# A change to a kernel

A Trainium2 kernel in Tile for eight cores. Each change is traced through the code before it is run; then its result is given, and at the end why.

## The inputs

The reference program's inputs, by name, type and shape, before any split over the cores:

~~~text
L0_attn_a_x: bfloat16 [8, 512, 256]
L0_attn_a_W_q: bfloat16 [256, 256]
L0_attn_a_W_k: bfloat16 [256, 256]
L0_attn_a_W_v: bfloat16 [256, 256]
L0_attn_b_q_w: bfloat16 [16, 64, 256]
L0_attn_b_q_b: bfloat16 [16, 1, 64]
L0_attn_b_k_w: bfloat16 [16, 64, 256]
L0_attn_b_k_b: bfloat16 [16, 1, 64]
L0_attn_b_v_w: bfloat16 [16, 64, 256]
L0_attn_b_v_b: bfloat16 [16, 1, 64]
L0_attn_b_l_w: bfloat16 [256, 1024]
L0_attn_b_l_b: bfloat16 [1, 256]
L0_ffn_W_r: bfloat16 [256, 256]
L0_ffn_W_k: bfloat16 [256, 256]
L0_ffn_W_v: bfloat16 [256, 256]
L0_ffn_mu_r: bfloat16 [256]
L0_ffn_mu_k: bfloat16 [256]
~~~

## The kernel

This version passes the check below.

~~~python
from contextlib import ExitStack
from concourse import bass, mybir
from concourse.masks import make_identity
from concourse.replica_groups import get_dma_mask_from_physical, logical_to_physical_core_id
BF = mybir.dt.bfloat16
F32 = mybir.dt.float32
AF = mybir.ActivationFunctionType
OP = mybir.AluOpType
AX = mybir.AxisListType
ET = mybir.EngineType
CORES = ("core_a", "core_b", "hbm")
L_MIN, L_MAX = 1e-20, 1e30
def input_shard_spec():
    return {"L0_attn_a_x": (CORES, None, None)}
def kernel(tc, ins, outs):
    nc = tc.nc
    out = outs[0]
    x_in = ins["L0_attn_a_x"]
    with tc.sbuf_pool(name="const", bufs=1) as cst, tc.sbuf_pool(name="rot", bufs=3) as rot, \
            tc.psum_pool(name="ps", bufs=1) as ps, tc.sbuf_pool(name="attn", bufs=2) as at, \
            tc.manual_schedule(engines={ET.PE, ET.Activation, ET.DVE, ET.Pool}):
        def bank(shape, dtype, name):
            return ps.tile(shape, dtype, name=name, tag="s", bufs=4)
        def bank2(shape, dtype, name):
            return ps.tile(shape, dtype, name=name, tag="pp", bufs=2)
        pid = nc.sync.partition_id()
        x_sb = cst.tile([128, 4, 256], BF, name="x_sb")
        xr = x_in[0].rearrange("(t p) d -> p t d", p=128)
        nc.sync.dma_start(out=x_sb[:, 0:2, :], in_=xr[:, 0:2, :])
        nc.scalar.dma_start(out=x_sb[:, 2:4, :], in_=xr[:, 2:4, :])
        nat = {}
        def load_nat(key, eng):
            t = cst.tile([128, 2, 256], BF, name="nat_" + key)
            eng.dma_start(out=t[:], in_=ins["L0_attn_a_W_" + key].rearrange("(c p) d -> p c d", p=128))
            nat[key] = t
        load_nat("k", nc.sync)
        load_nat("v", nc.scalar)
        load_nat("q", nc.sync)
        small = cst.tile([20, 128], BF, name="small")
        nc.sync.dma_start(out=small[16:18, :], in_=ins["L0_ffn_mu_r"].rearrange("(c p) -> c p", p=128))
        nc.sync.dma_start(out=small[18:20, :], in_=ins["L0_ffn_mu_k"].rearrange("(c p) -> c p", p=128))
        nc.sync.dma_start(out=small[0:8, :], in_=ins["L0_attn_b_q_b"].rearrange("(c h) o p -> c (h o p)", h=2))
        nc.sync.dma_start(out=small[8:16, :], in_=ins["L0_attn_b_k_b"].rearrange("(c h) o p -> c (h o p)", h=2))
        raw = {}
        for key in ("k", "r", "v"):
            raw[key] = cst.tile([128, 2, 256], BF, name="raw_" + key)
            for dc in range(2):
                nc.sync.dma_start(out=raw[key][:, dc, :], in_=ins["L0_ffn_W_" + key][:, dc * 128 : dc * 128 + 128], transpose=True)
        WB = {k: cst.tile([128, 2, 1024], BF, name="wb_" + k) for k in ("q", "k", "v")}
        for w in ("q", "k", "v"):
            for dc in range(2):
                src = ins["L0_attn_b_%s_w" % w].rearrange("h p d -> (h p) d")
                nc.sync.dma_start(out=WB[w][:, dc, :], in_=src[:, dc * 128 : dc * 128 + 128], transpose=True)
        vb_bc = cst.tile([128, 1024], BF, name="vb_bc")
        lb_bc = cst.tile([128, 256], BF, name="lb_bc")
        nc.sync.dma_start(out=lb_bc[:], in_=ins["L0_attn_b_l_b"].rearrange("o n -> (o n)").partition_broadcast(128))
        nc.sync.dma_start(out=vb_bc[:], in_=ins["L0_attn_b_v_b"].rearrange("h o p -> (o h p)").partition_broadcast(128))
        LWT = cst.tile([128, 8, 256], BF, name="lwt")
        for c in range(8):
            nc.sync.dma_start(out=LWT[:, c, :], in_=ins["L0_attn_b_l_w"][:, c * 128 : c * 128 + 128], transpose=True)
        warm = cst.tile([128, 1], F32, name="warm")
        nhalf = cst.tile([128, 8], F32, name="nhalf")
        nc.vector.memset(nhalf[:], -0.5)
        nc.scalar.activation(out=warm[:], in_=nhalf[:, 0:1], func=AF.Exp)
        zeros = cst.tile([128, 512], BF, name="zeros")
        nc.vector.memset(zeros[:], 0.0)
        ident = cst.tile([128, 128], BF, name="ident")
        make_identity(nc, ident[:])
        accs = [ps.tile([128, 2, 256], F32, name="acc%d" % i) for i in range(2)]
        def acc(t):
            return accs[t // 2][:, t % 2, :]
        def keep_warm(n):
            for _ in range(n):
                nc.tensor.matmul(accs[1][:], lhsT=zeros[:, 0:128], rhs=zeros[:], start=True, stop=True, skip_group_check=True)
        keep_warm(6)
        ones_c = cst.tile([128, 128], BF, name="ones_c")
        nc.gpsimd.memset(ones_c[:], 1.0 / 512.0)
        every = cst.tile([128, 8, 4, 256], BF, name="every")
        x4 = cst.tile([128, 4, 256], BF, name="x4")
        WT = {k: cst.tile([128, 2, 256], BF, name="wt_" + k) for k in ("q", "k", "v", "fk", "fr", "fv", "fk2", "fr2")}
        smallT = cst.tile([128, 20], F32, name="smallT")
        omu = cst.tile([128, 4], F32, name="omu")
        xT2 = cst.tile([128, 2, 513], BF, name="xT2")
        xT4 = cst.tile([128, 2, 513], BF, name="xT4")
        nc.gpsimd.memset(xT2[:, :, 0:1], 0.0)
        nc.gpsimd.memset(xT4[:, :, 0:1], 0.0)
        class LN:
            def __init__(self, src, xT, off, t0, n, tag):
                self.src, self.xT, self.off, self.t0, self.n, self.tag = src, xT, off, t0, n, "%s%d" % (tag, t0)
                self.st = cst.tile([128, n, 6], F32, name="st" + self.tag)
                self.mv = cst.tile([128, n, 2], F32, name="mv" + self.tag)
                self.rs = cst.tile([128, n], F32, name="rs" + self.tag)
                self.ve = cst.tile([128, n], F32, name="ve" + self.tag)
                self.xn = cst.tile([128, n, 256], BF, name="xn" + self.tag)
                self.pt = {}
            def bn(self, src=None):
                for i in range(self.n):
                    a = src(self.t0 + i) if src else self.src[:, self.t0 + i, :]
                    nc.vector.bn_stats(out=self.st[:, i, :], in_=a)
            def pow(self):
                for i in range(self.n):
                    nc.vector.bn_aggr(out=self.mv[:, i, :], in_=self.st[:, i, :])
                nc.vector.tensor_scalar(out=self.ve[:], in0=self.mv[:, :, 1], scalar1=1e-5, scalar2=None, op0=OP.add)
                nc.gpsimd.tensor_tensor(out=self.rs[:], in0=self.ve[:], in1=nhalf[:, 0 : self.n], op=OP.pow)
            def norm(self, i=None, src=None):
                for i in range(self.n) if i is None else [i]:
                    nc.vector.tensor_scalar(
                        out=self.xn[:, i, :], in0=src(self.t0 + i) if src else self.src[:, self.t0 + i, :], scalar1=self.mv[:, i, 0:1], scalar2=self.rs[:, i : i + 1],
                        op0=OP.subtract, op1=OP.mult,
                    )
            def tr(self, i, eng):
                pt = bank([128, 2, 128], BF, "pt" + self.tag)
                for dc in range(2):
                    nc.tensor.transpose(pt[:, dc, :], self.xn[:, i, dc * 128 : dc * 128 + 128], ident[:])
                c = self.off + (self.t0 + i) * 128
                if eng == "v":
                    nc.vector.tensor_copy(out=self.xT[:, :, c : c + 128], in_=pt[:])
                else:
                    nc.scalar.copy(out=self.xT[:, :, c : c + 128], in_=pt[:])
        xT1 = cst.tile([128, 2, 512], BF, name="xT1")
        a0, a1 = LN(x_sb, xT1, 0, 0, 2, "1"), LN(x_sb, xT1, 0, 2, 2, "1")
        for a in (a0, a1):
            a.bn()
            a.pow()
        a0.norm()
        a1.norm()
        for n, key in enumerate(("k", "v", "q")):
            pt = (bank, bank2, bank2)[n]([128, 2, 256], BF, "ptw")
            for ec in range(2):
                for dc in range(2):
                    nc.tensor.transpose(pt[:, dc, ec * 128 : ec * 128 + 128], nat[key][:, ec, dc * 128 : dc * 128 + 128], ident[:])
            nc.scalar.copy(out=WT[key][:], in_=pt[:])
        keep_warm(1)
        a0.tr(0, "s")
        a0.tr(1, "s")
        keep_warm(1)
        a1.tr(0, "v")
        a1.tr(1, "s")
        ss = cst.tile([128, 2, 4], F32, name="ss")
        ssc = cst.tile([128, 2, 4], F32, name="ssc")
        rn = cst.tile([128, 2, 4], F32, name="rn")
        kv = cst.tile([128, 4, 256], BF, name="kv")
        pg = acc(0)
        PR, PQ = {}, {}
        def a_mm(key):
            for p in range(2):
                two = (bank2 if key == "q" else bank)([128, 2, 256], F32, "p" + key)
                PR[key, p] = two
                for i in range(2):
                    t = 2 * p + i
                    for dc in range(2):
                        nc.tensor.matmul(two[:, i, :], lhsT=xT1[:, dc, t * 128 : t * 128 + 128], rhs=WT[key][:, dc, :], start=dc == 0 and i == 0, stop=dc == 1, skip_group_check=True)
                    PQ[key, t] = two[:, i, :]
        vsb = cst.tile([128, 4, 256], BF, name="vsb")
        def a_sq(j, t):
            junk = rot.tile([128, 256], BF, name="junk")
            nc.scalar.activation(out=junk[:], in_=PQ["kq"[j], t], func=AF.Square, accum_out=ss[:, j, t : t + 1])
        def a_pow(j, t):
            nc.vector.tensor_scalar(out=ssc[:, j, t : t + 2], in0=ss[:, j, t : t + 2], scalar1=1e-24, scalar2=None, op0=OP.max)
            nc.gpsimd.tensor_tensor(out=rn[:, j, t : t + 2], in0=ssc[:, j, t : t + 2], in1=nhalf[:, 0:2], op=OP.pow)
        def a_kv(t):
            nc.vector.scalar_tensor_tensor(out=kv[:, t, :], in0=PQ["k", t], scalar=rn[:, 0, t : t + 1], in1=vsb[:, t, :], op0=OP.mult, op1=OP.mult)
            nc.tensor.matmul(pg, lhsT=ones_c[:], rhs=kv[:, t, :], start=t == 0, stop=t == 3)
        def fscale(key, dc, eng=None):
            mu = 2 if key[0] == "k" else 0
            sc = omu[:, mu + dc : mu + dc + 1] if len(key) == 2 else smallT[:, 16 + mu + dc : 17 + mu + dc]
            if eng is None:
                nc.scalar.activation(out=WT["f" + key][:, dc, :], in_=raw[key[0]][:, dc, :], func=AF.Copy, scale=sc)
            else:
                eng.tensor_scalar(out=WT["f" + key][:, dc, :], in0=raw[key[0]][:, dc, :], scalar1=sc, scalar2=None, op0=OP.mult)
        a_mm("k")
        a_mm("v")
        a_mm("q")
        for t in range(4):
            a_sq(0, t)
        a_pow(0, 0)
        nc.vector.tensor_copy(out=vsb[:, 0:2, :], in_=PR["v", 0][:])
        nc.scalar.copy(out=vsb[:, 2:4, :], in_=PR["v", 1][:])
        a_pow(0, 2)
        for t in range(4):
            a_sq(1, t)
        keep_warm(3)
        a_kv(0)
        a_kv(1)
        a_pow(1, 0)
        a_kv(2)
        a_kv(3)
        a_pow(1, 2)
        QS = {}
        for t in range(2):
            QS[t] = rot.tile([128, 256], BF, name="qs", bufs=2)
            nc.vector.tensor_scalar(out=QS[t][:], in0=PQ["q", t], scalar1=rn[:, 1, t : t + 1], scalar2=None, op0=OP.mult)
        pts = bank([128, 20], BF, "pts")
        nc.tensor.transpose(pts[:], small[:], ident[0:20, 0:20])
        gf = cst.tile([128, 256], BF, name="gf")
        nc.scalar.copy(out=gf[:], in_=pg)
        qs2 = cst.tile([128, 256], BF, name="qs2")
        nc.scalar.activation(out=qs2[:], in_=PQ["q", 2], func=AF.Copy, scale=rn[:, 1, 2:3])
        nc.scalar.copy(out=smallT[:], in_=pts[:])
        keep_warm(11)
        x1 = cst.tile([128, 4, 256], BF, name="x1")
        b0, b1 = LN(x1, xT2, 1, 0, 2, "2"), LN(x1, xT2, 1, 2, 2, "2")
        QG = {}
        def x1_mul(t):
            QG[t] = rot.tile([128, 256], BF, name="qg", bufs=4)
            if t in QS:
                nc.vector.tensor_tensor(out=QG[t][:], in0=QS[t][:], in1=gf[:], op=OP.mult)
                return
            nc.vector.scalar_tensor_tensor(out=QG[t][:], in0=PQ["q", t], scalar=rn[:, 1, t : t + 1], in1=gf[:], op0=OP.mult, op1=OP.mult)
        def x1_add(t, eng):
            eng.tensor_tensor(out=x1[:, t, :], in0=QG[t][:], in1=x_sb[:, t, :], op=OP.add)
        x1_mul(0)
        x1_mul(1)
        QG[2] = rot.tile([128, 256], BF, name="qg", bufs=4)
        nc.gpsimd.tensor_tensor(out=QG[2][:], in0=qs2[:], in1=gf[:], op=OP.mult)
        nc.gpsimd.tensor_scalar(out=omu[:], in0=smallT[:, 16:20], scalar1=-1.0, scalar2=1.0, op0=OP.mult, op1=OP.add)
        x1_add(2, nc.gpsimd)
        x1_add(0, nc.vector)
        x1_add(1, nc.vector)
        for key in ("k", "k2", "r"):
            for dc in range(2):
                fscale(key, dc)
        b0.bn()
        b0.pow()
        x1_mul(3)
        nc.vector.bn_stats(out=b1.st[:, 0, :], in_=x1[:, 2, :])
        x1_add(3, nc.vector)
        b0.norm()
        nc.vector.bn_stats(out=b1.st[:, 1, :], in_=x1[:, 3, :])
        fscale("r2", 0, nc.gpsimd)
        b1.pow()
        b1.norm()
        class FFN:
            def __init__(self, src, dst, xT, t0, n, tag):
                self.src, self.dst, self.xT, self.t0, self.n, self.tag = src, dst, xT, t0, n, "%s%d" % (tag, t0)
                self.kact = cst.tile([128, 2, n * 128], BF, name="kact" + self.tag)
                self.rl = cst.tile([128, 2, n * 128], BF, name="rl" + self.tag)
                self.th = cst.tile([128, n, 256], BF, name="th" + self.tag)
                self.y = cst.tile([128, n, 256], BF, name="y" + self.tag)
            def k(self):
                c, w_ = self.t0 * 128, self.n * 128
                for e in range(2):
                    pk = bank([128, w_], F32, "pk" + self.tag)
                    n = 0
                    for w, off in (("fk", 1), ("fk2", 0)):
                        for dc in range(2):
                            nc.tensor.matmul(pk[:], lhsT=WT[w][:, dc, e * 128 : e * 128 + 128], rhs=self.xT[:, dc, off + c : off + c + w_], start=n == 0, stop=n == 3)
                            n += 1
                    nc.scalar.activation(out=self.rl[:, e, :], in_=pk[:], func=AF.Relu)
            def sq(self):
                for e in range(2):
                    nc.vector.tensor_tensor(out=self.kact[:, e, :], in0=self.rl[:, e, :], in1=self.rl[:, e, :], op=OP.mult)
            def r(self):
                pr = bank([128, self.n, 256], F32, "pr" + self.tag)
                for i in range(self.n):
                    c = (self.t0 + i) * 128
                    n = 0
                    for w, off in (("fr", 1), ("fr2", 0)):
                        for dc in range(2):
                            nc.tensor.matmul(pr[:, i, :], lhsT=self.xT[:, dc, off + c : off + c + 128], rhs=WT[w][:, dc, :], start=n == 0 and i == 0, stop=n == 3, skip_group_check=True)
                            n += 1
                nc.scalar.activation(out=self.th[:], in_=pr[:], func=AF.Tanh, scale=0.5)
            def o(self):
                self.po = bank2([128, self.n, 256], F32, "po" + self.tag)
                for i in range(self.n):
                    for e in range(2):
                        nc.tensor.matmul(self.po[:, i, :], lhsT=self.kact[:, e, i * 128 : i * 128 + 128], rhs=WT["fv"][:, e, :], start=e == 0 and i == 0, stop=e == 1, skip_group_check=True)
            def fin1(self, i):
                t = self.t0 + i
                nc.vector.scalar_tensor_tensor(out=self.y[:, i, :], in0=self.th[:, i, :], scalar=1.0, in1=self.po[:, i, :], op0=OP.add, op1=OP.mult)
                nc.vector.tensor_tensor(out=self.dst[:, t, :], in0=self.y[:, i, :], in1=self.src[:, t, :], op=OP.add)
            def fin(self):
                for i in range(self.n):
                    nc.vector.scalar_tensor_tensor(out=self.y[:, i, :], in0=self.th[:, i, :], scalar=1.0, in1=self.po[:, i, :], op0=OP.add, op1=OP.mult)
                for i in range(self.n):
                    t = self.t0 + i
                    nc.vector.tensor_tensor(out=self.dst[:, t, :], in0=self.y[:, i, :], in1=self.src[:, t, :], op=OP.add)
        x2 = cst.tile([128, 4, 256], BF, name="x2")
        f0, f1 = FFN(x1, x2, xT2, 0, 2, "2"), FFN(x1, x2, xT2, 2, 2, "2")
        xT3 = cst.tile([128, 2, 512], BF, name="xT3")
        c0, c1 = LN(x2, xT3, 0, 0, 2, "3"), LN(x2, xT3, 0, 2, 2, "3")
        fscale("r2", 1)
        nc.scalar.mul(out=WT["fv"][:], in_=raw["v"][:], mul=0.5)
        b0.tr(0, "s")
        b0.tr(1, "s")
        keep_warm(1)
        f0.k()
        f0.sq()
        b1.tr(0, "s")
        b1.tr(1, "v")
        f0.r()
        f0.o()
        f0.fin()
        f1.k()
        f1.sq()
        f1.r()
        c0.bn()
        c0.pow()
        f1.o()
        f1.fin()
        c1.bn()
        c1.pow()
        c0.norm()
        c1.norm()
        keep_warm(9)
        c0.tr(0, "s")
        c0.tr(1, "s")
        c1.tr(0, "v")
        c1.tr(1, "s")
        KQ0 = {}
        for w in ("q", "k"):
            KQ0[w] = bank([128, 256], F32, "kq0")
            for dc in range(2):
                nc.tensor.matmul(KQ0[w][:], lhsT=WB[w][:, dc, 0:128], rhs=xT3[:, dc, 0:256], start=dc == 0, stop=dc == 1)
        x3 = cst.tile([128, 4, 256], BF, name="x3")
        vv = cst.tile([128, 8, 4, 128], BF, name="vv")
        x2b = cst.tile([128, 4, 256], BF, name="x2b")
        lsum = cst.tile([128, 8, 4, 2], F32, name="lsum")
        rinv = cst.tile([128, 8, 4, 2], F32, name="rinv")
        QT, KT, E, VS, PC, CT, PV = {}, {}, {}, {}, {}, {}, {}
        def proj(hp, w):
            pp = bank2([128, 512], F32, "pp" + w)
            for dc in range(2):
                nc.tensor.matmul(pp[:], lhsT=WB[w][:, dc, hp * 128 : hp * 128 + 128], rhs=xT3[:, dc, :], start=dc == 0, stop=dc == 1)
            d = at.tile([128, 512], BF, name=w + "T")
            b = hp + (8 if w == "k" else 0)
            nc.vector.tensor_scalar(out=d[:], in0=pp[:], scalar1=smallT[:, b : b + 1], scalar2=None, op0=OP.add)
            (QT if w == "q" else KT)[hp] = d
        def vproj(hp):
            pp = bank2([128, 4, 128], F32, "ppv")
            for t in range(4):
                for dc in range(2):
                    nc.tensor.matmul(pp[:, t, :], lhsT=xT3[:, dc, t * 128 : t * 128 + 128], rhs=WB["v"][:, dc, hp * 128 : hp * 128 + 128], start=dc == 0 and t == 0, stop=dc == 1, skip_group_check=True)
            nc.vector.tensor_tensor(
                out=vv[:, hp], in0=pp[:], in1=vb_bc[:, hp * 128 : hp * 128 + 128].unsqueeze(1).to_broadcast([128, 4, 128]), op=OP.add)
        S = {}
        def scores(g):
            hp, kb = divmod(g, 4)
            for h in range(2):
                s = bank([128, 512], F32, "sc")
                r = slice(h * 64, h * 64 + 64)
                nc.tensor.matmul(s[:], lhsT=KT[hp][r, kb * 128 : kb * 128 + 128], rhs=QT[hp][r, :], start=True, stop=True)
                S[g, h] = s
        def exps(g):
            hp, kb = divmod(g, 4)
            if kb == 0:
                E[hp] = [at.tile([128, 4, 512], BF, name="E%d" % h, bufs=3) for h in range(2)]
                VS[hp] = at.tile([128, 4, 128], BF, name="vs")
            for h in range(2):
                nc.scalar.activation(out=E[hp][h][:, kb, :], in_=S.pop((g, h))[:], func=AF.Exp, scale=0.125, accum_out=lsum[:, hp, kb, h : h + 1])
        def vscale(hp, kbs):
            k0, k1 = kbs
            nc.vector.reciprocal(out=rinv[:, hp, k0:k1, :], in_=lsum[:, hp, k0:k1, :])
            for kb in range(k0, k1):
                nc.gpsimd.tensor_tensor(
                    out=VS[hp][:, kb, :].rearrange("p (h c) -> p h c", h=2),
                    in0=vv[:, hp, kb, :].rearrange("p (h c) -> p h c", h=2),
                    in1=rinv[:, hp, kb, :].unsqueeze(2).to_broadcast([128, 2, 64]),
                    op=OP.mult,
                )
        def av(hp, kbs):
            if kbs[0] == 0:
                PC[hp] = bank2([128, 512], F32, "pc")
            for kb in range(*kbs):
                for h in range(2):
                    nc.tensor.matmul(PC[hp][h * 64 : h * 64 + 64, :], lhsT=VS[hp][:, kb, h * 64 : h * 64 + 64], rhs=E[hp][h][:, kb, :], start=kb == 0, stop=kb == 3)
        def ctx_evac(hp, split=False):
            CT[hp] = at.tile([128, 512], BF, name="cT")
            if split:
                nc.vector.tensor_copy(out=CT[hp][:, 0:256], in_=PC[hp][:, 0:256])
                nc.scalar.copy(out=CT[hp][:, 256:512], in_=PC[hp][:, 256:512])
            else:
                nc.vector.tensor_copy(out=CT[hp][:], in_=PC[hp][:])
        def outp(hp, ts):
            for t in range(*ts):
                nc.tensor.matmul(acc(t), lhsT=CT[hp][:, t * 128 : t * 128 + 128], rhs=LWT[:, hp, :], start=False, stop=hp == 7, skip_group_check=True)
        def first_kq():
            for w, D, b in (("q", QT, 0), ("k", KT, 8)):
                D[0] = at.tile([128, 512], BF, name=w + "T")
                p2 = bank2([128, 256], F32, "kq1")
                for dc in range(2):
                    nc.tensor.matmul(p2[:], lhsT=WB[w][:, dc, 0:128], rhs=xT3[:, dc, 256:512], start=dc == 0, stop=dc == 1)
                nc.scalar.activation(out=D[0][:, 0:256], in_=KQ0[w][:], func=AF.Identity, bias=smallT[:, b : b + 1])
                nc.vector.tensor_scalar(out=D[0][:, 256:512], in0=p2[:], scalar1=smallT[:, b : b + 1], scalar2=None, op0=OP.add)
        first_kq()
        for t in range(4):
            nc.gpsimd.tensor_tensor(out=x2b[:, t, :], in0=x2[:, t, :], in1=lb_bc[:], op=OP.add)
        def residual():
            for t in range(4):
                nc.tensor.matmul(acc(t), lhsT=ident[:], rhs=x2b[:, t, :], start=t % 2 == 0, stop=False, skip_group_check=True)
        ones_1 = cst.tile([128, 1], BF, name="ones_1")
        nc.gpsimd.memset(ones_1[:], 1.0)
        below = cst.tile([128, 64], F32, name="below")
        okay6 = cst.tile([128, 56], BF, name="okay6")
        okay = cst.tile([128, 9], BF, name="okay")
        flag = cst.tile([1, 1], mybir.dt.int32, name="flag")
        sums = lsum[:].rearrange("p a b c -> p (a b c)")
        def in_range(dst, c0, c1):
            nc.vector.tensor_scalar(out=below[:, c0:c1], in0=sums[:, c0:c1], scalar1=L_MAX, scalar2=None, op0=OP.is_le)
            nc.vector.scalar_tensor_tensor(out=dst, in0=sums[:, c0:c1], scalar=L_MIN, in1=below[:, c0:c1], op0=OP.is_ge, op1=OP.mult)
        P7 = []
        def av7(kbs):
            if kbs[0] == 0:
                P7.extend(bank2([128, 256], F32, "pc7") for _ in range(2))
            for kb in range(*kbs):
                for c in range(2):
                    for h in range(2):
                        nc.tensor.matmul(P7[c][h * 64 : h * 64 + 64, :], lhsT=VS[7][:, kb, h * 64 : h * 64 + 64], rhs=E[7][h][:, kb, c * 256 : c * 256 + 256], start=kb == 0, stop=kb == 3)
        pieces = ((0, 0, 128), (1, 0, 128), (2, 0, 128), (3, 0, 64), (3, 64, 128))
        stack = ExitStack()
        scores(0)
        for hp in range(7):
            g = hp * 4
            if hp >= 1:
                vscale(hp - 1, (0, 4))
            exps(g)
            proj(hp + 1, "q")
            scores(g + 1)
            exps(g + 1)
            proj(hp + 1, "k")
            vproj(hp)
            if hp == 1:
                residual()
            if hp >= 2:
                outp(hp - 2, (0, 4))
            scores(g + 2)
            scores(g + 3)
            exps(g + 2)
            exps(g + 3)
            if hp >= 1:
                av(hp - 1, (0, 4))
                ctx_evac(hp - 1)
            if hp == 4:
                cc = stack.enter_context(tc.collective(replica_groups=[list(range(8))], shared_outs=[every[:]], sems=len(pieces)))
            scores(g + 4)
        vscale(6, (0, 4))
        exps(28)
        vproj(7)
        scores(29)
        exps(29)
        in_range(okay6[:], 0, 56)
        nc.vector.tensor_reduce(out=okay[:, 8:9], in_=okay6[:], axis=AX.X, op=OP.min)
        outp(5, (0, 4))
        vscale(7, (0, 1))
        scores(30)
        exps(30)
        av(6, (0, 4))
        ctx_evac(6)
        vscale(7, (1, 2))
        scores(31)
        exps(31)
        outp(6, (0, 4))
        av7((0, 2))
        vscale(7, (2, 3))
        av7((2, 3))
        nc.vector.reciprocal(out=rinv[:, 7, 3:4, :], in_=lsum[:, 7, 3:4, :])
        nc.vector.tensor_tensor(
            out=VS[7][:, 3, :].rearrange("p (h c) -> p h c", h=2),
            in0=vv[:, 7, 3, :].rearrange("p (h c) -> p h c", h=2),
            in1=rinv[:, 7, 3, :].unsqueeze(2).to_broadcast([128, 2, 64]),
            op=OP.mult,
        )
        in_range(okay[:, 0:8], 56, 64)
        av7((3, 4))
        cnt = bank([1, 9], F32, "cnt")
        nc.tensor.matmul(cnt[:], lhsT=ones_1[:], rhs=okay[:], start=True, stop=True)
        CT[7] = at.tile([128, 512], BF, name="cT")
        for c in range(2):
            nc.scalar.copy(out=CT[7][:, c * 256 : c * 256 + 256], in_=P7[c][:])
        nc.vector.tensor_reduce(out=flag[:], in_=cnt[:], axis=AX.X, op=OP.min)
        outp(7, (0, 4))
        fv = nc.values_load(flag[0:1, 0:1])
        with tc.If(fv < 128, preferred_fallthrough_block=False):
            residual()
            fb = {w: cst.tile([128, 512], BF, name="fb_" + w) for w in ("q", "k", "c")}
            fbb = cst.tile([128, 2], F32, name="fbb")
            fe = [cst.tile([128, 4, 512], BF, name="fe%d" % h) for h in range(2)]
            fvs = cst.tile([128, 4, 128], BF, name="fvs")
            fl = cst.tile([128, 4, 2], F32, name="fl")
            fr = cst.tile([128, 4, 2], F32, name="fr")
            mx = cst.tile([128, 1], F32, name="mx")
            nmx = cst.tile([128, 1], F32, name="nmx")
            with tc.For_i(0, 8) as i:
                for n, w in enumerate(("q", "k")):
                    nc.vector.tensor_copy(out=fbb[:, n : n + 1], in_=smallT[:, bass.ds(i + 8 * n, 1)])
                    pp = bank2([128, 512], F32, "fpp")
                    for dc in range(2):
                        nc.tensor.matmul(pp[:], lhsT=WB[w][:, dc, bass.ds(i * 128, 128)], rhs=xT3[:, dc, :], start=dc == 0, stop=dc == 1)
                    nc.vector.tensor_scalar(out=fb[w][:], in0=pp[:], scalar1=fbb[:, n : n + 1], scalar2=None, op0=OP.add)
                for kb in range(4):
                    for h in range(2):
                        sc = bank([128, 512], F32, "fsc")
                        r = slice(h * 64, h * 64 + 64)
                        nc.tensor.matmul(sc[:], lhsT=fb["k"][r, kb * 128 : kb * 128 + 128], rhs=fb["q"][r, :], start=True, stop=True)
                        nc.vector.tensor_reduce(out=mx[:], in_=sc[:], axis=AX.X, op=OP.max)
                        nc.vector.tensor_scalar(out=nmx[:], in0=mx[:], scalar1=-0.125, scalar2=None, op0=OP.mult)
                        nc.scalar.activation(out=fe[h][:, kb, :], in_=sc[:], func=AF.Exp, scale=0.125, bias=nmx[:], accum_out=fl[:, kb, h : h + 1])
                nc.vector.reciprocal(out=fr[:], in_=fl[:])
                for kb in range(4):
                    nc.vector.tensor_tensor(
                        out=fvs[:, kb, :].rearrange("p (h c) -> p h c", h=2),
                        in0=vv[:, bass.ds(i, 1), kb, :].rearrange("p o (h c) -> p (o h) c", h=2),
                        in1=fr[:, kb, :].unsqueeze(2).to_broadcast([128, 2, 64]),
                        op=OP.mult,
                    )
                pc = bank2([128, 512], F32, "fpc")
                for kb in range(4):
                    for h in range(2):
                        nc.tensor.matmul(pc[h * 64 : h * 64 + 64, :], lhsT=fvs[:, kb, h * 64 : h * 64 + 64], rhs=fe[h][:, kb, :], start=kb == 0, stop=kb == 3)
                nc.vector.tensor_copy(out=fb["c"][:], in_=pc[:])
                for t in range(4):
                    nc.tensor.matmul(acc(t), lhsT=fb["c"][:, t * 128 : t * 128 + 128], rhs=LWT[:, bass.ds(i, 1), :].rearrange("p o d -> p (o d)"), start=False, stop=False, skip_group_check=True)
        spare = bank([128, 512], F32, "spare")
        def keep_warm_tail(n):
            for _ in range(n):
                nc.tensor.matmul(spare[:], lhsT=zeros[:, 0:128], rhs=zeros[:], start=True, stop=True, skip_group_check=True)
        units = ((0, 1), (1, 1), (2, 1), (3, 1))
        d = [LN(x3, xT4, 1, t0, n, "4") for t0, n in units]
        g = [FFN(x3, x4, xT4, t0, n, "4") for t0, n in units]
        keep_warm_tail(4)
        nc.scalar.copy(out=x3[:, 2:4, :], in_=accs[1][:])
        d[0].bn(acc)
        d[0].pow()
        d[1].bn(acc)
        for t in range(2):
            nc.scalar.copy(out=x3[:, t, :], in_=acc(t))
        d[1].pow()
        d[0].norm()
        d[0].tr(0, "s")
        keep_warm_tail(1)
        g[0].k()
        d[2].bn()
        d[1].norm()
        d[1].tr(0, "s")
        d[2].pow()
        d[3].bn()
        d[3].pow()
        g[0].sq()
        g[0].r()
        d[2].norm()
        d[3].norm()
        g[0].o()
        g[0].fin()
        g[1].k()
        d[2].tr(0, "s")
        g[1].r()
        g[1].sq()
        g[1].o()
        g[1].fin()
        g[2].k()
        d[3].tr(0, "s")
        g[2].r()
        g[2].sq()
        g[2].o()
        g[2].fin()
        g[3].k()
        g[3].r()
        g[3].sq()
        g[3].o()
        g[3].fin()
        for arm in tc.SwitchCoreId([ET.Pool], n=128):
            rank = arm.logical % 8
            base = arm.logical - rank
            here = arm.pa.phys
            root = logical_to_physical_core_id(base, 0)
            if rank == 0:
                cc.wait_entry_barrier(synchronizes=[every[:]])
                for j, (t, p0, p1) in enumerate(pieces):
                    total = 0
                    for r in range(1, 8):
                        total += bin(get_dma_mask_from_physical(logical_to_physical_core_id(base + r, 0), root)).count("1")
                    cc.wait_inc(cc.sems[j], total, acquire=[every[p0:p1, :, t, :]])
            else:
                for j, (t, p0, p1) in enumerate(pieces):
                    cc.remote_dma(
                        every[p0:p1, rank, t, :], x4[p0:p1, t, :],
                        remote_sem=cc.sems[j], pid=root % 8, routing_id=arm.pa.rid,
                        dma_engine_mask=get_dma_mask_from_physical(here, root))
        with tc.If(pid == 0, preferred_fallthrough_block=True):
            for j, (t, p0, p1) in enumerate(pieces):
                rows = slice(t * 128 + p0, t * 128 + p1)
                if p0 == 0:
                    nc.sync.dma_start(out=out[0, t * 128 : t * 128 + 128, :], in_=x4[:, t, :])
                nc.sync.dma_start(out=out[1:8, rows, :].rearrange("b p d -> p b d"), in_=every[p0:p1, 1:8, t, :])
        stack.close()
~~~

## The check

Each version is built for the chip and then run in the instruction-level simulator with its race detector on. The run must end, and the outputs must be finite and agree with the reference within bounds. A version can fail by a data race, a semaphore race, a deadlock, NaN or inf, wrong values, a read of memory that it has not written, or a refusal by the build. The simulator fills memory that was never written with NaN and refuses most reads of bytes that still belong to an earlier tile. Tile gives a tile its slot at its first write; tiles of one tag take their slots in the order in which the code first writes them, while other ready work may be reordered; a deadlock over slots is found when the kernel is built.

## Change 1, to the kernel above

~~~diff
--- before.py
+++ after.py
@@ -469,6 +469,22 @@
             nc.scalar.copy(out=CT[7][:, c * 256 : c * 256 + 256], in_=P7[c][:])
         nc.vector.tensor_reduce(out=flag[:], in_=cnt[:], axis=AX.X, op=OP.min)
         outp(7, (0, 4))
+        spare = bank([128, 512], F32, "spare")
+        def keep_warm_tail(n):
+            for _ in range(n):
+                nc.tensor.matmul(spare[:], lhsT=zeros[:, 0:128], rhs=zeros[:], start=True, stop=True, skip_group_check=True)
+        units = ((0, 1), (1, 1), (2, 1), (3, 1))
+        d = [LN(x3, xT4, 1, t0, n, "4") for t0, n in units]
+        g = [FFN(x3, x4, xT4, t0, n, "4") for t0, n in units]
+        def ln_start():
+            nc.scalar.copy(out=x3[:, 2:4, :], in_=accs[1][:])
+            d[0].bn(acc)
+            d[0].pow()
+            d[1].bn(acc)
+            for t in range(2):
+                nc.scalar.copy(out=x3[:, t, :], in_=acc(t))
+        keep_warm_tail(2)
+        ln_start()
         fv = nc.values_load(flag[0:1, 0:1])
         with tc.If(fv < 128, preferred_fallthrough_block=False):
             residual()
@@ -489,7 +505,7 @@
                     nc.vector.tensor_scalar(out=fb[w][:], in0=pp[:], scalar1=fbb[:, n : n + 1], scalar2=None, op0=OP.add)
                 for kb in range(4):
                     for h in range(2):
-                        sc = bank([128, 512], F32, "fsc")
+                        sc = bank2([128, 512], F32, "fsc")
                         r = slice(h * 64, h * 64 + 64)
                         nc.tensor.matmul(sc[:], lhsT=fb["k"][r, kb * 128 : kb * 128 + 128], rhs=fb["q"][r, :], start=True, stop=True)
                         nc.vector.tensor_reduce(out=mx[:], in_=sc[:], axis=AX.X, op=OP.max)
@@ -510,22 +526,10 @@
                 nc.vector.tensor_copy(out=fb["c"][:], in_=pc[:])
                 for t in range(4):
                     nc.tensor.matmul(acc(t), lhsT=fb["c"][:, t * 128 : t * 128 + 128], rhs=LWT[:, bass.ds(i, 1), :].rearrange("p o d -> p (o d)"), start=False, stop=False, skip_group_check=True)
-        spare = bank([128, 512], F32, "spare")
-        def keep_warm_tail(n):
-            for _ in range(n):
-                nc.tensor.matmul(spare[:], lhsT=zeros[:, 0:128], rhs=zeros[:], start=True, stop=True, skip_group_check=True)
-        units = ((0, 1), (1, 1), (2, 1), (3, 1))
-        d = [LN(x3, xT4, 1, t0, n, "4") for t0, n in units]
-        g = [FFN(x3, x4, xT4, t0, n, "4") for t0, n in units]
-        keep_warm_tail(4)
-        nc.scalar.copy(out=x3[:, 2:4, :], in_=accs[1][:])
-        d[0].bn(acc)
-        d[0].pow()
-        d[1].bn(acc)
-        for t in range(2):
-            nc.scalar.copy(out=x3[:, t, :], in_=acc(t))
+            ln_start()
+        keep_warm_tail(2)
+        d[0].norm()
         d[1].pow()
-        d[0].norm()
         d[0].tr(0, "s")
         keep_warm_tail(1)
         g[0].k()
~~~

### Trace

1. The hunks in order.
 - Hunk 1: `spare`, `keep_warm_tail`, `units`, `d`, `g` move ahead of `fv = nc.values_load(...)`. A new `ln_start()` holds the copies into `x3`, `d[0].bn(acc)`, `d[0].pow()`, `d[1].bn(acc)`. `keep_warm_tail(2)` and `ln_start()` then run before the `If`. Touches: tag "s" (`spare`), `accs`, `x3`, `d[0].st/mv/ve/rs`, `d[1].st`.
 - Hunk 2: `fsc` moves from tag "s" (bufs=4) to tag "pp" (bufs=2).
 - Hunk 3: the old block after the `If` goes; `ln_start()` is called as the last line of the `If` body, outside `For_i`. After the `If`: `keep_warm_tail(2)`, `d[0].norm()`, `d[1].pow()`, with the last two swapped against the old order.

2. Names before use. `x3` and `xT4` are cst tiles made before this point; `x4` is made beside `every`. `LN` and `FFN` are classes defined far above. `acc` is a function. `ln_start` makes no tile, so a second call does not repeat a tile name; the LN tiles that it writes ("st40", "mv40" and so on) come from the constructors, which run once. Names close.

3. Normal path, `fv >= 128`: do the early reads see the finished sum? `outp(7, (0, 4))` writes `acc(0..3)` with `start=False, stop=True`, on PE. `nc.scalar.copy(out=x3[:, 2:4, :], in_=accs[1][:])` and `d[0].bn(acc)` follow in program order and read the same PSUM tiles, so Tile makes RAW waits from PE. Nothing between `outp(7)` and the old position wrote `accs` on this path, so the values are the same as the old ones. `keep_warm_tail` writes `spare`, not `accs[1]`, so the sum is not overwritten by the zeros matmul.

4. Two readers of one bank: `d[1].bn(acc)` is DVE on `accs[0]`, and `nc.scalar.copy(out=x3[:, t, :], in_=acc(t))` is ACT on `accs[0]`. The Trainium skill's PSUM page says even read against read on one bank and quadrant collides. Both go through one PSUM tile, `accs[0]`, and Tile serializes any pair of accesses by two engines to the same bank of a tensor. `accs[1]` is read only by ACT while DVE is on `accs[0]`: different banks. PE writes `spare`, a third bank. No collision.

5. Fallback path, `fv < 128`: does `residual()` overwrite `accs` while the first `ln_start()` still reads them? `residual()` starts with `start=t % 2 == 0`, so t=0 clears the bits of `accs[0]`'s bank and t=1 finds clear bits and overwrites; t=2 and t=3 do likewise for `accs[1]`. These PE writes are WAR against ACT copies and DVE `bn_stats`, which Tile tracks on the tile. The loop adds i=0, then i=3, then i=7, each with `start=False`. Then the second `ln_start()` rereads `accs` after the last matmul, a RAW. Its writes to `x3`, `st`, `mv`, `ve`, `rs` replace the whole of what the first call wrote: `x3[:, 2:4]`, `x3[:, 0]`, `x3[:, 1]`, `d[0]` all, `d[1].st`. So no stale statistic survives into the tail.

6. Is anything derived from the first `ln_start()` used before the branch and not redone? `d[1].pow()`, `d[0].norm()`, `d[2].bn()`, `d[3].bn()` all stand after the `If`. They read `d[1].st`, `x3[:, 0]`, `d[0].mv/rs`, `x3[:, 2]`, `x3[:, 3]`, each rewritten inside the branch. Closed.

7. Swap of `d[0].norm()` and `d[1].pow()`: `norm` reads `mv[:, i, 0:1]` and `rs` of `d[0]`, already written; `pow` of `d[1]` writes `d[1]`'s own `mv`, `ve`, `rs`. `d[1].norm()` still comes later, after `g[0].k()` and `d[2].bn()`. The tiles are disjoint, so the swap moves time only.

8. Slots of "s". First-write order near the end: scores(30) two, scores(31) two, `cnt`, `spare`. Four slots: `cnt` waits for a score tile of g=30, released by `exps(30)`; `spare` takes the other g=30 slot. Those exps stand before `av7` and wait on nothing after `spare`. `spare` then lives until `keep_warm_tail(1)` after `d[0].tr(0, "s")`. Meanwhile the `pt4` tile needs one slot out of the other three; `cnt` is released after `nc.vector.tensor_reduce(out=flag[:], ...)` and the g=31 tiles after `exps(31)`. `g[0].k()` comes after the last `spare` write. No PE instruction waits on a slot whose release needs a later PE instruction.

9. Slots of "pp" in the fallback loop. Per trip: `fpp` q, `fpp` k, eight `fsc`, one `fpc`, 11 tiles over 2 slots. Trip i=0: the two `fpp` take the slots of `P7[0]` and `P7[1]`, released by the ACT copies into `CT[7]`, before the branch. `fsc` 0 takes the slot freed by the DVE `tensor_scalar` to `fb["q"]`; `fsc` 1 the one freed for `fb["k"]`. Its matmul needs both `fb` anyway. `fsc` 2 waits for `Exp` of `fsc` 0, which needs `nmx` from DVE, which needs only `fsc` 0. The last, `fsc` 7, waits for `fsc` 5; `fpc` waits for `fsc` 6's exp and for `fvs`. Trip 3 and trip 7 repeat it. No three tiles are needed at once, so two slots suffice.

10. Is a tile held across the `If` a problem? `spare` is allocated before and written after, as `accs` and `x3` are. With `fsc` off tag "s", the branch allocates nothing from "s", so the allocator state of that tag is the same on both arms.

11. Pool within the branch: the second `d[0].pow()` adds `nc.gpsimd.tensor_tensor(... op=OP.pow)` there. Operands `ve`, `nhalf`, `rs` are SBUF, legal for GpSimd. Its consumer, `d[0].norm()` on DVE after the `If`, is ordered by Tile's semaphores; the same op on Pool before the branch writes `rs` first, a WAW tracked on one tile. The Pool collective wait stands later in `SwitchCoreId` and uses `cc.sems`, untouched.

12. NaN along the way: if the fallback is taken, `accs` may hold inf or NaN at the first `ln_start()`. Those bytes go only to `x3` and statistics, all rewritten in the branch (step 5). With sums in range the fallback is not taken and the values are finite. Whether the check's input takes it is not printed. Nothing NaN reaches the output either way.

13. Space: no SBUF tile is added, and PSUM stays 2 + 4 + 2 = 8 banks.

14. Weighing: no race, cycle or stale read was found. The riskiest new access is the early read of `accs` before a branch that may rebuild them; it is closed by `ln_start()` at the end of the `If` body, which rewrites every byte the tail uses. What remains uncertain is the builder's handling of Pool work and of `spare` across the branch. The forecast is a pass.

Verdict before the run: it passes the check (chance of passing: 86 in 100).

### Result

The version passed the check.

## Why change 1 passed

A near version deadlocked:

~~~text
concourse.bass_interp.DeadlockException: Deadlock detected!
Tile fsc_1221 (needed by I-1183, BassTileConditionalBlock from kernel.py::489) is waiting for a slot of tag 's' of pool 'ps' (bufs=4); only 1 of that tag's slots is held (by spare_1129), but this control-flow block can't start until as many are free as its body uses.
If the tiles on a line above must be live at the same time, raise bufs= for their tag or give some of them another tag.
Core 0, ins I-1288, InstMatmult from kernel.py::475 deadlocked waiting for instruction I-1183, BassTileConditionalBlock from kernel.py::489 to start in instruction I-1288
[cut]
~~~

From that version to this one:

~~~diff
--- before.py
+++ after.py
@@ -506,5 +506,5 @@
                 for kb in range(4):
                     for h in range(2):
-                        sc = bank([128, 512], F32, "fsc")
+                        sc = bank2([128, 512], F32, "fsc")
                         r = slice(h * 64, h * 64 + 64)
                         nc.tensor.matmul(sc[:], lhsT=fb["k"][r, kb * 128 : kb * 128 + 128], rhs=fb["q"][r, :], start=True, stop=True)
~~~

The place most likely to break is the conditional block, because `spare` now lives across it: `spare = bank([128, 512], F32, "spare")` and `keep_warm_tail(2)` run before the `If`, and `keep_warm_tail(2)` writes it again after.

The near version kept `sc = bank([128, 512], F32, "fsc")`. Its message says the block "can't start until as many are free as its body uses", that tag 's' has `bufs=4`, and that one slot is held by `spare_1129`. The release of `spare` needs its later matmuls (`InstMatmult` I-1288), which wait for the block to start. The body used tag "s" for eight `fsc` tiles per trip, so it evidently wanted all four slots; three were free. The rule, that a control-flow block reserves its slots before it starts, comes from the message.

The passing version takes `fsc` from `bank2`, tag "pp", `bufs=2`. The body then asks nothing of tag "s". Both "pp" slots can be free at the block: `P7[0]` and `P7[1]` are released by the copies into `CT[7]`, and the tail's first `po` tile comes after the block.

The reread of `accs` after `residual()` is covered by `ln_start()` at the end of the `If` body.

On a chip. No chip run of this version is shown, and a pass in the simulator leaves that open.

The trace in hindsight. Step 10 decided it: with `fsc` off tag "s", "the branch allocates nothing from "s"". It did not state the reservation rule, which only the message gives; step 9 tested slots tile by tile instead, though its release of the `P7` slots "before the branch" is what the rule needs. Step 8 is false in "`spare` then lives until `keep_warm_tail(1)` after `d[0].tr(0, "s")`" only if a later use exists; none is printed, so it holds. Step 5's list of rewritten bytes recounts correctly: `x3` 2:4, 0 and 1, all of `d[0]`, `d[1].st`. The pass settles the doubt in step 14 about `spare` across the branch. Whether the test input enters the fallback is not printed, so its values there are not shown. Two side remarks are false. Step 10 says `spare` is written after the `If` "as `accs` and `x3` are": in this version neither is written there, since `x3` is only read and `accs` is not touched. Step 11 speaks of a "Pool collective wait" that uses `cc.sems`: `cc.wait_inc` without `block_collective=True` executes nothing on Pool and makes later accesses to its `acquire=` buffers wait. Step 5 names only three of the loop's eight trips. None of these changes the forecast.

To carry over. When a tile is moved to live across an `If` whose body does not use it, check that the block's body does not need every slot of that tile's tag, because the block starts only when as many slots of the tag are free as its body uses.
